# First full kernel: conditioned GRU, gated linear scan, LSTM-like cell and top-2 expert layer in raw Bass

A Trainium2 kernel in raw Bass, reviewed for correctness before it was run.

## The reference

~~~python
import numpy as np
import jax
import jax.numpy as jnp
def _softmax(x, axis=-1):
    return jax.nn.softmax(x, axis=axis)
def _gelu(x):
    return jax.nn.gelu(x, approximate=True)
def _silu(x):
    return jax.nn.silu(x)
def _sigmoid(x):
    return jax.nn.sigmoid(x)
def _layernorm(x, axis=-1, eps=1e-05):
    m = jnp.mean(x, axis=axis, keepdims=True)
    v = jnp.var(x, axis=axis, keepdims=True)
    return (x - m) / jnp.sqrt(v + eps)
def _scatter_add(tgt, idx, src, axis=0):
    return tgt.at[idx].add(src)
def _segment_sum(src, seg, n):
    return jax.ops.segment_sum(src, seg, n)
kernel_name = 'mk_cond_resid_d4_seqx_r4_9261a8'
def setup_inputs(seed: int=0):
    np.random.seed(seed)
    _w = jnp.asarray
    def _rec_inputs():
        import jax
        import jax.numpy as jnp
        _rk = jax.random.key(seed)
        x = 4.136e-05 + 0.9999 * jax.random.normal(jax.random.fold_in(_rk, 1), (8, 256, 256), jnp.float32)
        _lenS = 256 - jax.random.randint(jax.random.fold_in(_rk, 7), (8,), 0, max(1, 256 // 4) + 1, jnp.int32)
        _lenS2 = 256 - jax.random.randint(jax.random.fold_in(_rk, 8), (8,), 0, max(1, 256 // 4) + 1, jnp.int32)
        cond_1024 = -0.00608245 + 1.00131 * jax.random.normal(jax.random.fold_in(_rk, 11), (8, 256), jnp.float32)
        return (x, cond_1024)
    x, cond_1024 = _rec_inputs()
    def _L0_cond_setup():
        import jax, jax.numpy as jnp
        import numpy as np
        B, T, D_IN, V_IN, E = (64, 128, 256, 256, 256)
        key = jax.random.key(seed)
        ks = jax.random.split(key, 16)
        s = 0.01
        return {'video': jax.random.normal(ks[0], (B, V_IN), jnp.float32), 'seq': jax.random.normal(ks[1], (B, T, D_IN), jnp.float32), 'W_z': jax.random.normal(ks[2], (D_IN, E), jnp.float32) * s, 'U_z': jax.random.normal(ks[3], (E, E), jnp.float32) * s, 'C_z': jax.random.normal(ks[4], (V_IN, E), jnp.float32) * s, 'b_z': jnp.zeros((E,), jnp.float32), 'W_r': jax.random.normal(ks[5], (D_IN, E), jnp.float32) * s, 'U_r': jax.random.normal(ks[6], (E, E), jnp.float32) * s, 'C_r': jax.random.normal(ks[7], (V_IN, E), jnp.float32) * s, 'b_r': jnp.zeros((E,), jnp.float32), 'W': jax.random.normal(ks[8], (D_IN, E), jnp.float32) * s, 'U': jax.random.normal(ks[9], (E, E), jnp.float32) * s, 'C': jax.random.normal(ks[10], (V_IN, E), jnp.float32) * s, 'b': jnp.zeros((E,), jnp.float32)}
    _L0_cond_all = _L0_cond_setup()
    _L0_cond_in = {k: v for k, v in _L0_cond_all.items() if k in ('W_z', 'U_z', 'C_z', 'b_z', 'W_r', 'U_r', 'C_r', 'b_r', 'W', 'U', 'C', 'b')}
    del _L0_cond_all
    def _L1_cond_setup():
        import jax, jax.numpy as jnp
        import numpy as np
        EPS = 1e-08
        key = jax.random.key(seed)
        ks = jax.random.split(key, 8)
        B, S, D, H = (8, 512, 256, 256)
        scale = 1.0 / np.sqrt(D)
        return {'input_seq': jax.random.normal(ks[0], (B, S, D), dtype=jnp.float32), 'initial_hidden': jax.random.normal(ks[1], (B, H), dtype=jnp.float32), 'W_f': jax.random.normal(ks[2], (H, D), dtype=jnp.float32) * scale, 'b_f': jnp.zeros((H,), dtype=jnp.float32), 'W_i': jax.random.normal(ks[3], (H, D), dtype=jnp.float32) * scale, 'b_i': jnp.zeros((H,), dtype=jnp.float32), 'W_h': jax.random.normal(ks[4], (H, D), dtype=jnp.float32) * scale, 'b_h': jnp.zeros((H,), dtype=jnp.float32)}
    _L1_cond_all = _L1_cond_setup()
    _L1_cond_in = {k: v for k, v in _L1_cond_all.items() if k in ('W_f', 'b_f', 'W_i', 'b_i', 'W_h', 'b_h')}
    del _L1_cond_all
    def _L2_cond_setup():
        import jax, jax.numpy as jnp
        import numpy as np
        B, L, D_IN, D = (64, 128, 256, 256)
        key = jax.random.key(seed)
        k1, k2, k3, k4, k5 = jax.random.split(key, 5)
        x = jax.random.normal(k1, (B, L, D_IN), dtype=jnp.float32)
        Wk = jax.random.normal(k2, (D_IN, 3 * D), dtype=jnp.float32) * (1.0 / np.sqrt(D_IN))
        Wr = jax.random.normal(k3, (D, 3 * D), dtype=jnp.float32) * (1.0 / np.sqrt(D))
        c0 = jax.random.normal(k4, (B, D), dtype=jnp.float32)
        h0 = jax.random.normal(k5, (B, D), dtype=jnp.float32)
        return {'x': x, 'Wk': Wk, 'Wr': Wr, 'c0': c0, 'h0': h0}
    _L2_cond_all = _L2_cond_setup()
    _L2_cond_in = {k: v for k, v in _L2_cond_all.items() if k in ('Wk', 'Wr')}
    del _L2_cond_all
    def _L3_cond_setup():
        import jax, jax.numpy as jnp
        import numpy as np
        NUM_EXPERTS = 4
        TOP_K = 2
        key = jax.random.key(seed)
        ks = jax.random.split(key, 16)
        B, L, D, E, H = (8, 192, 256, NUM_EXPERTS, 1024)
        s = 0.02
        return {'context_c': jax.random.normal(ks[0], (B, L, D), jnp.float32), 'time_cond': jax.random.normal(ks[1], (B, D), jnp.float32), 'gate_w': jax.random.normal(ks[2], (3 * D, E), jnp.float32) * s, 'gate_b': jnp.zeros((E,), jnp.float32), 'time_w': jax.random.normal(ks[3], (D, 2 * E), jnp.float32) * s, 'time_b': jnp.zeros((2 * E,), jnp.float32), 'ew1': jax.random.normal(ks[4], (E, D, H), jnp.float32) * s, 'eb1': jnp.zeros((E, H), jnp.float32), 'ew2': jax.random.normal(ks[5], (E, H, D), jnp.float32) * s, 'eb2': jnp.zeros((E, D), jnp.float32), 'sw1': jax.random.normal(ks[6], (D, H), jnp.float32) * s, 'sb1': jnp.zeros((H,), jnp.float32), 'sw2': jax.random.normal(ks[7], (H, D), jnp.float32) * s, 'sb2': jnp.zeros((D,), jnp.float32)}
    _L3_cond_all = _L3_cond_setup()
    _L3_cond_in = {k: v for k, v in _L3_cond_all.items() if k in ('gate_w', 'gate_b', 'time_w', 'time_b', 'ew1', 'eb1', 'ew2', 'eb2', 'sw1', 'sb1', 'sw2', 'sb2')}
    del _L3_cond_all
    return {'x': x, 'cond_1024': cond_1024, 'L0_cond_W_z': _L0_cond_in['W_z'], 'L0_cond_U_z': _L0_cond_in['U_z'], 'L0_cond_C_z': _L0_cond_in['C_z'], 'L0_cond_b_z': _L0_cond_in['b_z'], 'L0_cond_W_r': _L0_cond_in['W_r'], 'L0_cond_U_r': _L0_cond_in['U_r'], 'L0_cond_C_r': _L0_cond_in['C_r'], 'L0_cond_b_r': _L0_cond_in['b_r'], 'L0_cond_W': _L0_cond_in['W'], 'L0_cond_U': _L0_cond_in['U'], 'L0_cond_C': _L0_cond_in['C'], 'L0_cond_b': _L0_cond_in['b'], 'L1_cond_W_f': _L1_cond_in['W_f'], 'L1_cond_b_f': _L1_cond_in['b_f'], 'L1_cond_W_i': _L1_cond_in['W_i'], 'L1_cond_b_i': _L1_cond_in['b_i'], 'L1_cond_W_h': _L1_cond_in['W_h'], 'L1_cond_b_h': _L1_cond_in['b_h'], 'L2_cond_Wk': _L2_cond_in['Wk'], 'L2_cond_Wr': _L2_cond_in['Wr'], 'L3_cond_gate_w': _L3_cond_in['gate_w'], 'L3_cond_gate_b': _L3_cond_in['gate_b'], 'L3_cond_time_w': _L3_cond_in['time_w'], 'L3_cond_time_b': _L3_cond_in['time_b'], 'L3_cond_ew1': _L3_cond_in['ew1'], 'L3_cond_eb1': _L3_cond_in['eb1'], 'L3_cond_ew2': _L3_cond_in['ew2'], 'L3_cond_eb2': _L3_cond_in['eb2'], 'L3_cond_sw1': _L3_cond_in['sw1'], 'L3_cond_sb1': _L3_cond_in['sb1'], 'L3_cond_sw2': _L3_cond_in['sw2'], 'L3_cond_sb2': _L3_cond_in['sb2']}
def reference(x, cond_1024, L0_cond_W_z, L0_cond_U_z, L0_cond_C_z, L0_cond_b_z, L0_cond_W_r, L0_cond_U_r, L0_cond_C_r, L0_cond_b_r, L0_cond_W, L0_cond_U, L0_cond_C, L0_cond_b, L1_cond_W_f, L1_cond_b_f, L1_cond_W_i, L1_cond_b_i, L1_cond_W_h, L1_cond_b_h, L2_cond_Wk, L2_cond_Wr, L3_cond_gate_w, L3_cond_gate_b, L3_cond_time_w, L3_cond_time_b, L3_cond_ew1, L3_cond_eb1, L3_cond_ew2, L3_cond_eb2, L3_cond_sw1, L3_cond_sb1, L3_cond_sw2, L3_cond_sb2):
    import jax
    import jax.numpy as jnp
    def _L0_cond_ref(video, seq, W_z, U_z, C_z, b_z, W_r, U_r, C_r, b_r, W, U, C, b):
        import jax, jax.numpy as jnp
        import numpy as np
        B, T, D_IN, V_IN, E = (64, 128, 256, 256, 256)
        vz = video @ C_z + b_z
        vr = video @ C_r + b_r
        vh = video @ C + b
        xz = jnp.einsum('btd,de->bte', seq, W_z)
        xr = jnp.einsum('btd,de->bte', seq, W_r)
        xh = jnp.einsum('btd,de->bte', seq, W)
        def step(h, xs):
            xzt, xrt, xht = xs
            z = jax.nn.sigmoid(xzt + h @ U_z + vz)
            r = jax.nn.sigmoid(xrt + h @ U_r + vr)
            hh = jnp.tanh(xht + r * h @ U + vh)
            h_new = (1.0 - z) * h + z * hh
            return (h_new, h_new)
        h0 = jnp.zeros((seq.shape[0], U.shape[0]), seq.dtype)
        xs = (jnp.swapaxes(xz, 0, 1), jnp.swapaxes(xr, 0, 1), jnp.swapaxes(xh, 0, 1))
        _, out_t = jax.lax.scan(step, h0, xs)
        return jnp.swapaxes(out_t, 0, 1)
    def _L1_cond_ref(input_seq, initial_hidden, W_f, b_f, W_i, b_i, W_h, b_h):
        import jax, jax.numpy as jnp
        import numpy as np
        EPS = 1e-08
        forget_gate = jax.nn.sigmoid(jnp.einsum('bsd,hd->bsh', input_seq, W_f) + b_f)
        input_gate = jax.nn.sigmoid(jnp.einsum('bsd,hd->bsh', input_seq, W_i) + b_i)
        gate_sum = forget_gate + input_gate + EPS
        forget_norm = forget_gate / gate_sum
        input_norm = input_gate / gate_sum
        candidate = jnp.einsum('bsd,hd->bsh', input_seq, W_h) + b_h
        new_info = input_norm * candidate
        log_ret = jnp.log(forget_norm + EPS)
        log_cumprod = jnp.cumsum(log_ret, axis=1)
        B, _, H = log_cumprod.shape
        padded = jnp.concatenate([jnp.zeros((B, 1, H), dtype=log_cumprod.dtype), log_cumprod], axis=1)
        scaling = jnp.exp(log_cumprod[:, -1:, :] - padded[:, :-1, :])
        hidden = jnp.cumsum(scaling * new_info, axis=1)
        hidden = hidden + jnp.exp(log_cumprod) * initial_hidden[:, None, :]
        return hidden
    def _L2_cond_ref(x, Wk, Wr, c0, h0):
        import jax, jax.numpy as jnp
        import numpy as np
        B, L, D_IN, D = (64, 128, 256, 256)
        x_proj = jnp.einsum('bli,ig->blg', x, Wk)
        def step(carry, xp_t):
            c, h = carry
            gates = xp_t + h @ Wr
            f, o, g = jnp.split(gates, 3, axis=-1)
            sf = jax.nn.sigmoid(f)
            c_new = c * sf + (1.0 - sf) * jnp.tanh(g)
            h_new = jax.nn.sigmoid(o) * jnp.tanh(c_new)
            return ((c_new, h_new), h_new)
        _, hs = jax.lax.scan(step, (c0, h0), jnp.swapaxes(x_proj, 0, 1))
        return jnp.swapaxes(hs, 0, 1)
    def _L3_cond_ref(context_c, time_cond, gate_w, gate_b, time_w, time_b, ew1, eb1, ew2, eb2, sw1, sb1, sw2, sb2):
        import jax, jax.numpy as jnp
        import numpy as np
        NUM_EXPERTS = 4
        TOP_K = 2
        B, L, D = context_c.shape
        E, K = (NUM_EXPERTS, TOP_K)
        L_head = L_wrist = L // 3
        head = context_c[:, :L_head]
        wrist = context_c[:, L_head:L_head + L_wrist]
        proprio = context_c[:, L_head + L_wrist:]
        full_agg = context_c.mean(axis=1)
        hp_agg = jnp.concatenate([head, proprio], axis=1).mean(axis=1)
        wp_agg = jnp.concatenate([wrist, proprio], axis=1).mean(axis=1)
        gate_in = jnp.concatenate([full_agg, hp_agg, wp_agg], axis=-1)
        gate_logits = gate_in @ gate_w + gate_b
        mod = jax.nn.silu(time_cond) @ time_w + time_b
        scale, shift = jnp.split(mod, 2, axis=-1)
        gate_logits = gate_logits * (1.0 + scale) + shift
        gate_scores = jax.nn.softmax(gate_logits, axis=-1)
        topk_w, topk_i = jax.lax.top_k(gate_scores, K)
        topk_w = topk_w / (topk_w.sum(axis=-1, keepdims=True) + 1e-08)
        onehot = (topk_i[..., None] == jnp.arange(E)[None, None, :]).astype(context_c.dtype)
        w_be = jnp.sum(topk_w[..., None] * onehot, axis=1)
        mask = np.ones((E, L), dtype=np.float32)
        mask[1, L_head:L_head + L_wrist] = 0.0
        mask[2, :L_head] = 0.0
        mask = jnp.asarray(mask)
        out = jnp.zeros_like(context_c)
        for e in range(E):
            h = jax.nn.gelu(context_c @ ew1[e] + eb1[e], approximate=True)
            y = h @ ew2[e] + eb2[e]
            out = out + w_be[:, e][:, None, None] * mask[e][None, :, None] * y
        shared = jax.nn.gelu(context_c @ sw1 + sb1, approximate=True) @ sw2 + sb2
        return out + shared
    x = x + _L0_cond_ref(cond_1024, x, L0_cond_W_z, L0_cond_U_z, L0_cond_C_z, L0_cond_b_z, L0_cond_W_r, L0_cond_U_r, L0_cond_C_r, L0_cond_b_r, L0_cond_W, L0_cond_U, L0_cond_C, L0_cond_b)
    x = x + _L1_cond_ref(x, cond_1024, L1_cond_W_f, L1_cond_b_f, L1_cond_W_i, L1_cond_b_i, L1_cond_W_h, L1_cond_b_h)
    x = x + _L2_cond_ref(x, L2_cond_Wk, L2_cond_Wr, cond_1024, cond_1024)
    x = x + _L3_cond_ref(x, cond_1024, L3_cond_gate_w, L3_cond_gate_b, L3_cond_time_w, L3_cond_time_b, L3_cond_ew1, L3_cond_eb1, L3_cond_ew2, L3_cond_eb2, L3_cond_sw1, L3_cond_sb1, L3_cond_sw2, L3_cond_sb2)
    return x
_drawn_inputs = setup_inputs
def setup_inputs(seed=0):
    import zlib
    import numpy as np
    out = dict(_drawn_inputs(seed))
    spreads = {'L0_cond_b_z': (0.0, 2.0),
     'L0_cond_b_r': (0.0, 2.0),
     'L0_cond_b': (0.0, 0.1),
     'L1_cond_b_f': (0.0, 2.0),
     'L1_cond_b_i': (0.0, 2.0),
     'L1_cond_b_h': (0.0, 2.0),
     'L3_cond_gate_b': (0.0, 0.1),
     'L3_cond_time_b': (0.0, 0.1),
     'L3_cond_eb1': (0.0, 0.372),
     'L3_cond_eb2': (0.0, 0.1),
     'L3_cond_sb1': (0.0, 0.1),
     'L3_cond_sb2': (0.0, 0.1)}
    factors = {'L0_cond_W_z': 7.08,
     'L0_cond_U_z': 44.523,
     'L0_cond_C_z': 8.0,
     'L0_cond_W_r': 24.781,
     'L0_cond_U_r': 64.0,
     'L0_cond_C_r': 29.16,
     'L0_cond_U': 4.033,
     'L1_cond_W_f': 5.573,
     'L1_cond_W_i': 5.311,
     'L1_cond_W_h': 2.859}
    for name, (base, spread) in spreads.items():
        noise = np.random.default_rng([zlib.crc32(name.encode()), seed]).standard_normal(out[name].shape)
        drawn = base * np.exp(spread * noise) if base else spread * noise
        out[name] = jnp.asarray(drawn.astype(out[name].dtype))
    for name, factor in factors.items():
        out[name] = (out[name] * factor).astype(out[name].dtype)
    return out
~~~

## The kernel

A first version; none has passed the check yet.

The kernel runs all four residual layers on one core and keeps the activations in SBUF throughout, transposed so that features lie on partitions and tokens run as t*8+b. Large matmuls use fp16 hi/lo splits of operands, with weights pre-scaled by 64, to keep close to fp32 accuracy. Recurrent steps seed PSUM with the stored input projection through a scaled identity and then accumulate the hidden-state products. Hand-placed semaphores order five engine programs, while GpSimd splits the later weights in the background and the expert layer streams tokens in four tiles of 512.

~~~python
from contextlib import ExitStack
import concourse.bass as bass
from concourse import mybir
F32 = mybir.dt.float32
F16 = mybir.dt.float16
ACT = mybir.ActivationFunctionType
ALU = mybir.AluOpType
AX_X = mybir.AxisListType.X
P = 128
B, T, D = 8, 256, 256
K = D // P
TOK = B * T
SPLIT_SCALE = 64.0
UNSCALE = 1.0 / SPLIT_SCALE
EPS = 1e-8
E = 4
HID = 1024
FC = HID // P
NT = 512
TT = NT // B
N_TILES = TOK // NT
SUB = NT // P
UNROLL = 4
L_HEAD = T // 3
L_PROPRIO = T - 2 * L_HEAD
STAGE = 1024
N_STAGE = 2
WK_PIECE = 2 * -(-K * 3 * D // STAGE)
N_BLOCKS = (E + 1) * FC
def build(nc, xT, condT, w0, u0, c0, b0, w1, b1, wk, wr, gate_w, time_w, small_b, eb1, eb2,
          ew1, ew2, ident, bsel, lower, mask_tok, mask_col, out):
    with ExitStack() as ctx:
        def sb(name, shape, dt=F32):
            return ctx.enter_context(nc.sbuf_tensor(name, shape, dt))
        def sem(name):
            return ctx.enter_context(nc.semaphore(name))
        X = sb("X", [P, K, TOK])
        XS = sb("XS", [P, 2 * K * TOK], F16)
        Xh = XS[:, 0:K * TOK].rearrange("p (k n) -> p k n", k=K)
        Xl = XS[:, K * TOK:2 * K * TOK].rearrange("p (k n) -> p k n", k=K)
        bufD = XS[:, :].bitcast(F32).rearrange("p (k n) -> p k n", k=K)
        pre = sb("pre", [P, 3 * K * TOK])
        pre16 = pre[:, :].bitcast(F16)
        PREh = pre16[:, 0:T * 48].rearrange("p (t c) -> p t c", c=48)
        PREl = pre16[:, T * 48:2 * T * 48].rearrange("p (t c) -> p t c", c=48)
        bufA, bufB, bufC = (pre[:, i * K * TOK:(i + 1) * K * TOK].rearrange("p (k n) -> p k n", k=K)
                            for i in range(3))
        preproj = sb("preproj", [P, NT])
        G = pre[:, 0:2 * NT].rearrange("p (s n) -> p s n", s=2)
        Gh = pre16[:, 4 * NT:6 * NT].rearrange("p (s n) -> p s n", s=2)
        Gl = pre16[:, 6 * NT:8 * NT].rearrange("p (s n) -> p s n", s=2)
        ACC = pre[:, 4 * NT:4 * NT + SUB * D].rearrange("p (s n) -> p s n", s=SUB)
        stage = sb("stage", [P, N_STAGE, STAGE])
        W0h, W0l = sb("W0h", [P, K, 3 * D], F16), sb("W0l", [P, K, 3 * D], F16)
        U0h, U0l = sb("U0h", [P, K, 3 * D], F16), sb("U0l", [P, K, 3 * D], F16)
        W1h, W1l = sb("W1h", [P, K, 3 * D], F16), sb("W1l", [P, K, 3 * D], F16)
        Wkh, Wkl = W0h, W0l
        Wrh, Wrl = sb("Wrh", [P, K, 3 * D], F16), sb("Wrl", [P, K, 3 * D], F16)
        E1h, E1l = sb("E1h", [P, E + 1, K * HID], F16), sb("E1l", [P, E + 1, K * HID], F16)
        E2h, E2l = sb("E2h", [P, E + 1, FC * D], F16), sb("E2l", [P, E + 1, FC * D], F16)
        I = sb("I", [P, P], F32)
        I64 = sb("I64", [P, P], F16)
        cond = sb("cond", [P, K, B])
        v0 = sb("v0", [P, 3 * K, B])
        b0s = sb("b0s", [P, 3 * K])
        b1s = sb("b1s", [P, 3 * K])
        eb1s = sb("eb1s", [P, (E + 1) * FC])
        hh_ = sb("h_hi", [P, K * B], F16)
        hl_ = sb("h_lo", [P, K * B], F16)
        h32 = sb("h32", [P, K * B])
        rhh, rhl, rh32 = sb("rh_hi", [P, K * B], F16), sb("rh_lo", [P, K * B], F16), sb("rh32", [P, K * B])
        gr, gz, gh = sb("gr", [P, K * B]), sb("gz", [P, K * B]), sb("gh", [P, K * B])
        nah, zh = sb("nah", [P, K * B]), sb("zh", [P, K * B])
        zeros, eps, mark = sb("zeros", [P, T]), sb("eps", [P, 1]), sb("mark", [P, 8])
        cell, tcell = sb("cell", [P, K * B]), sb("tcell", [P, K * B])
        sgc, silu = sb("sgc", [P, K, B]), sb("silu", [P, K, B])
        gws = sb("gws", [P, 3 * K, E])
        tws = sb("tws", [P, K, 2 * E])
        sbb = sb("sbb", [B, 3 * E])
        seg = sb("seg", [P, 3, K * B])
        agg = sb("agg", [P, 3, K * B])
        lg, mod, ex, sc = sb("lg", [B, E]), sb("mod", [B, 2 * E]), sb("ex", [B, E]), sb("sc", [B, E])
        mx, sm, rs = sb("mx", [B, 1]), sb("sm", [B, 1]), sb("rs", [B, 1])
        g3, q3, low = sb("g3", [B, E, E]), sb("q3", [B, E, E]), sb("low", [B, E * E])
        rank, sel5 = sb("rank", [B, E]), sb("sel5", [B, E + 1])
        bs = sb("bs", [B, P])
        mtok, wtok = sb("mtok", [P, T * B // P, E]), sb("wtok", [P, T * B // P, E])
        mcol = sb("mcol", [E + 1, TOK], F16)
        wc = sb("wc", [E + 1, P])
        wch, wcl = sb("wch", [E + 1, P], F16), sb("wcl", [E + 1, P], F16)
        wcolh, wcoll = (pre16[0:E + 1, (4 + i) * TOK:(5 + i) * TOK] for i in range(2))
        eb2s, eb2h, eb2l = sb("eb2s", [E + 1, D]), sb("eb2h", [E + 1, D], F16), sb("eb2l", [E + 1, D], F16)
        bank = [ctx.enter_context(nc.psum_tensor(f"bank{i}", [P, 512], F32)) for i in range(8)]
        in_w0, in_u0, in_small, in_late = sem("in_w0"), sem("in_u0"), sem("in_small"), sem("in_late")
        in_x = [sem(f"in_x{i}") for i in range(N_TILES)]
        staged = [sem(f"staged{i}") for i in range(N_STAGE)]
        stage_free = sem("stage_free")
        late_split = sem("late_split")
        out_done = sem("out_done")
        dve_step, pool_step, act_step = sem("dve_step"), sem("pool_step"), sem("act_step")
        w0_ready, u0_ready, x0_split = sem("w0_ready"), sem("u0_ready"), sem("x0_split")
        v_psum, v_ready, p0_psum, p0_free = (sem(n) for n in (
            "v_psum", "v_ready", "p0_psum", "p0_free"))
        r_psum, z_psum, hh_psum = sem("r_psum"), sem("z_psum"), sem("hh_psum")
        r_sig, z_sig, hh_tanh = sem("r_sig"), sem("z_sig"), sem("hh_tanh")
        rh_hi_ready, rh_32_ready, rh_lo_ready = sem("rh_hi_ready"), sem("rh_32_ready"), sem("rh_lo_ready")
        nah_ready, zh_ready = sem("nah_ready"), sem("zh_ready")
        h_hi_ready, h_32_ready, h_lo_ready = sem("h_hi_ready"), sem("h_32_ready"), sem("h_lo_ready")
        x1_added = sem("x1_added")
        x1_split, p1_psum, p1_free = sem("x1_split"), sem("p1_psum"), sem("p1_free")
        gates1, logs1, lc1, exps1, elc1 = (sem(n) for n in ("gates1", "logs1", "lc1", "exps1", "elc1"))
        norm1 = sem("norm1")
        x2_split, p2_psum, p2_hi, p2_free = sem("x2_split"), sem("p2_psum"), sem("p2_hi"), sem("p2_free")
        g_psum, f_psum, o_psum = sem("g_psum"), sem("f_psum"), sem("o_psum")
        g_tanh, f_sig, o_sig, c_tanh = sem("g_tanh"), sem("f_sig"), sem("o_sig"), sem("c_tanh")
        d_ready, m_ready, c_ready = sem("d_ready"), sem("m_ready"), sem("c_ready")
        s_hi_ready, s_32_ready, s_lo_ready = sem("s_hi_ready"), sem("s_32_ready"), sem("s_lo_ready")
        x3_added = sem("x3_added")
        x3_split, silu_ready, agg_ready, gate_psum = (sem(n) for n in (
            "x3_split", "silu_ready", "agg_ready", "gate_psum"))
        sgc_ready, mx_ready, ex_ready, sel_ready, wsel_psum, w_ready = (sem(n) for n in (
            "sgc_ready", "mx_ready", "ex_ready", "sel_ready", "wsel_psum", "w_ready"))
        up_psum, gelu_ready, gh_ready, gl_ready, down_done, y_psum, y_free, out_ready = (sem(n) for n in (
            "up_psum", "gelu_ready", "gh_ready", "gl_ready", "down_done", "y_psum", "y_free", "out_ready"))
        block = ctx.enter_context(nc.Block())
        flat = lambda t: t[:, :, :].rearrange("p a n -> p (a n)")
        pieces = []
        for src, hi, lo, n in ((w1, flat(W1h), flat(W1l), K * 3 * D), (wr, flat(Wrh), flat(Wrl), K * 3 * D),
                               (wk, flat(Wkh), flat(Wkl), K * 3 * D),
                               (ew1, flat(E1h), flat(E1l), (E + 1) * K * HID),
                               (ew2, flat(E2h), flat(E2l), (E + 1) * FC * D)):
            for a in range(0, n, STAGE):
                m = min(STAGE, n - a)
                pieces.append((src[:, a:a + m], hi[:, a:a + m], lo[:, a:a + m], m))
        stage_u0 = pre[:, 0:K * 3 * D]
        stage_w0 = pre[:, K * 3 * D:2 * K * 3 * D]
        stage_c0 = stage[:, :, :].rearrange("p s n -> p (s n)")[:, 0:K * 3 * D].rearrange("p (k n) -> p k n", k=K)
        @block.sync
        def _(sp):
            sp.dma_start(stage_w0, w0).then_inc(in_w0, 16)
            for i in range(N_TILES):
                cols = slice(i * NT, (i + 1) * NT)
                sp.dma_start(X[:, :, cols], xT[:, :, cols]).then_inc(in_x[i], 16)
                if i == 0:
                    for dst, src in ((cond[:, :, :], condT), (b0s[:, :], b0), (I[:, :], ident)):
                        sp.dma_start(dst, src).then_inc(in_small, 16)
                    sp.dma_start(stage_c0, c0).then_inc(in_small, 16)
                    sp.dma_start(stage_u0, u0).then_inc(in_u0, 16)
            for dst, src in ((b1s[:, :], b1), (eb1s[:, :], eb1), (eb2s[:, :], eb2), (gws[:, :, :], gate_w),
                             (tws[:, :, :], time_w), (sbb[:, :], small_b), (low[:, :], lower), (bs[:, :], bsel),
                             (mtok[:, :, :], mask_tok), (mcol[:, :], mask_col)):
                sp.dma_start(dst, src).then_inc(in_late, 16)
            sp.wait_ge(v_psum, 1)
            for n, (src, _, _, m) in enumerate(pieces):
                if n >= N_STAGE:
                    sp.wait_ge(stage_free, n - N_STAGE + 1)
                sp.dma_start(stage[:, n % N_STAGE, 0:m], src).then_inc(staged[n % N_STAGE], 16)
            with sp.Fori(0, N_TILES) as st:
                for s in range(SUB):
                    sp.wait_ge(out_ready, st * SUB + (s + 1))
                    sp.dma_start(out[:, bass.ds(st * TT + s * (P // B), P // B), :].rearrange("b t d -> t b d"),
                                 ACC[:, s, :]).then_inc(out_done, 16)
            sp.wait_ge(out_done, 16 * N_TILES * SUB + 16)
        @block.gpsimd
        def _(pool):
            for n, (_, hi, lo, m) in enumerate(pieces):
                src = stage[:, n % N_STAGE, 0:m]
                pool.wait_ge(staged[n % N_STAGE], 16 * (n // N_STAGE + 1))
                nc.gpsimd.tensor_scalar(src, src, SPLIT_SCALE, 1.0, ALU.mult, ALU.mult).then_inc(pool_step, 1)
                pool.wait_ge(pool_step, 2 * n + 1)
                if n == WK_PIECE:
                    pool.wait_ge(p0_psum, N_TILES * 3 * K)
                nc.gpsimd.tensor_copy(hi, src).then_inc(pool_step, 1)
                pool.wait_ge(pool_step, 2 * n + 2)
                nc.gpsimd.tensor_tensor(lo, src, hi, ALU.subtract).then_inc(stage_free, 1)
        def products(out_ap, wh, wl, ah, al, m, start):
            cols = slice(m * P, (m + 1) * P)
            for k in range(K):
                for n, (w, a) in enumerate(((wh, ah), (wl, ah), (wh, al))):
                    last = nc.tensor.matmul(out_ap, w[:, k, cols], a[:, k], start=start and k == 0 and n == 0,
                                            stop=k == K - 1 and n == 2)
            return last
        def halves(t):
            return t[:, :].rearrange("p (k b) -> p k b", k=K)
        def gate_products(psum, wh, wl, a, gate, part):
            last = None
            for m in range(K):
                for k in range(K):
                    cols = slice((gate * K + m) * P, (gate * K + m + 1) * P)
                    for w in ((wh, wl) if part == "hi" else (wh,)):
                        last = nc.tensor.matmul(psum[:, m * B:(m + 1) * B], w[:, k, cols], a[:, k * B:(k + 1) * B],
                                                start=False, stop=part == "lo" and m == K - 1 and k == K - 1,
                                                skip_group_check=True)
            return last
        def seed(psum, t, gate):
            for n, part in enumerate((PREh, PREl)):
                src = part[:, bass.ds(t, 1), gate * K * B:(gate + 1) * K * B].rearrange("p t c -> p (t c)")
                nc.tensor.matmul(psum[:, 0:K * B], I64[:, :], src, start=n == 0, stop=False, skip_group_check=True)
        @block.tensor
        def _(pe):
            pe.wait_ge(in_small, 64)
            for g in range(3 * K):
                for k in range(K):
                    last = nc.tensor.matmul(bank[7][:, g * B:(g + 1) * B], stage_c0[:, k, g * P:(g + 1) * P],
                                            cond[:, k, :], start=k == 0, stop=k == K - 1)
            last.then_inc(v_psum, 1)
            pe.wait_ge(w0_ready, 1)
            for i in range(N_TILES):
                pe.wait_ge(x0_split, i + 1)
                for g in range(3 * K):
                    n = i * 3 * K + g
                    if n >= 2:
                        pe.wait_ge(p0_free, n - 1)
                    cols = slice(i * NT, (i + 1) * NT)
                    products(bank[n % 2][:, :], W0h, W0l, Xh[:, :, cols], Xl[:, :, cols], g, True).then_inc(p0_psum, 1)
            R, Z, H = bank[2], bank[3], bank[4]
            pe.wait_ge(p0_free, N_TILES * 3 * K)
            pe.wait_ge(u0_ready, 1)
            with pe.Fori(0, T - UNROLL + 1, UNROLL) as t0:
                for u in range(UNROLL):
                    t = t0 + u
                    seed(R, t, 0)
                    seed(Z, t, 1)
                    pe.wait_ge(h_hi_ready, t + 1)
                    gate_products(R, U0h, U0l, hh_, 0, "hi")
                    pe.wait_ge(h_lo_ready, t + 1)
                    gate_products(R, U0h, U0l, hl_, 0, "lo").then_inc(r_psum, 1)
                    gate_products(Z, U0h, U0l, hh_, 1, "hi")
                    gate_products(Z, U0h, U0l, hl_, 1, "lo").then_inc(z_psum, 1)
                    seed(H, t, 2)
                    pe.wait_ge(rh_hi_ready, t + 1)
                    gate_products(H, U0h, U0l, rhh, 2, "hi")
                    pe.wait_ge(rh_lo_ready, t + 1)
                    gate_products(H, U0h, U0l, rhl, 2, "lo").then_inc(hh_psum, 1)
                    pe.wait_ge(z_sig, t + 1)
            pe.wait_ge(stage_free, 2)
            for i in range(N_TILES):
                pe.wait_ge(x1_split, i + 1)
                for g in range(3 * K):
                    n = i * 3 * K + g
                    if n >= 2:
                        pe.wait_ge(p1_free, n - 1)
                    cols = slice(i * NT, (i + 1) * NT)
                    products(bank[n % 2][:, :], W1h, W1l, Xh[:, :, cols], Xl[:, :, cols], g, True).then_inc(p1_psum, 1)
            pe.wait_ge(stage_free, 6)
            for i in range(N_TILES):
                pe.wait_ge(x2_split, i + 1)
                for g in range(3 * K):
                    n = i * 3 * K + g
                    if n >= 2:
                        pe.wait_ge(p2_free, n - 1)
                    cols = slice(i * NT, (i + 1) * NT)
                    products(bank[n % 2][:, :], Wkh, Wkl, Xh[:, :, cols], Xl[:, :, cols], g, True).then_inc(p2_psum, 1)
            Fb, Ob, Gb = bank[2], bank[3], bank[4]
            pe.wait_ge(p2_free, N_TILES * 3 * K)
            with pe.Fori(0, T - UNROLL + 1, UNROLL) as t0:
                for u in range(UNROLL):
                    t = t0 + u
                    seed(Gb, t, 2)
                    seed(Fb, t, 0)
                    seed(Ob, t, 1)
                    pe.wait_ge(s_hi_ready, t + 1)
                    gate_products(Gb, Wrh, Wrl, hh_, 2, "hi")
                    pe.wait_ge(s_lo_ready, t + 1)
                    gate_products(Gb, Wrh, Wrl, hl_, 2, "lo").then_inc(g_psum, 1)
                    gate_products(Fb, Wrh, Wrl, hh_, 0, "hi")
                    gate_products(Fb, Wrh, Wrl, hl_, 0, "lo").then_inc(f_psum, 1)
                    gate_products(Ob, Wrh, Wrl, hh_, 1, "hi")
                    gate_products(Ob, Wrh, Wrl, hl_, 1, "lo").then_inc(o_psum, 1)
                    pe.wait_ge(o_sig, t + 1)
            pe.wait_ge(in_late, 160)
            pe.wait_ge(silu_ready, 1)
            for k in range(K):
                nc.tensor.matmul(bank[7][0:B, 0:2 * E], silu[:, k, :], tws[:, k, :], start=k == 0, stop=k == K - 1)
            pe.wait_ge(agg_ready, 1)
            for a in range(3):
                for k in range(K):
                    last = nc.tensor.matmul(bank[6][0:B, 0:E], agg[:, a, k * B:(k + 1) * B], gws[:, a * K + k, :],
                                            start=a == 0 and k == 0, stop=a == 2 and k == K - 1)
            last.then_inc(gate_psum, 1)
            pe.wait_ge(sel_ready, 1)
            nc.tensor.matmul(bank[7][:, 0:E], bs[:, :], sel5[:, 0:E], start=True, stop=True)
            nc.tensor.matmul(bank[6][0:E + 1, 0:P], sel5[:, :], bs[:, :], start=True, stop=True).then_inc(wsel_psum, 1)
            pe.wait_ge(w_ready, 1)
            pe.wait_ge(stage_free, len(pieces))
            def up(st, n):
                e, f = divmod(n, FC)
                if n >= 2:
                    pe.wait_ge(gelu_ready, st * N_BLOCKS + (n - 1))
                for k in range(K):
                    cols = slice(k * HID + f * P, k * HID + (f + 1) * P)
                    for j, (w, a) in enumerate(((E1h, Xh), (E1l, Xh), (E1h, Xl))):
                        last = nc.tensor.matmul(bank[n % 2][:, :], w[:, e, cols], a[:, k, bass.ds(st * NT, NT)],
                                                start=k == 0 and j == 0, stop=k == K - 1 and j == 2)
                last.then_inc(up_psum, 1)
            def down(st, n):
                e, f = divmod(n, FC)
                if f == 0:
                    pe.wait_ge(y_free, st * ((E + 1) * SUB) + (e * SUB + 1))
                pe.wait_ge(gh_ready, st * N_BLOCKS + (n + 1))
                for part, weights in ((Gh, (E2h, E2l)), (Gl, (E2h,))):
                    if part is Gl:
                        pe.wait_ge(gl_ready, st * N_BLOCKS + (n + 2))
                    for s in range(SUB):
                        for w in weights:
                            last = nc.tensor.matmul(bank[2 + s][:, 0:D], part[:, n % 2, s * P:(s + 1) * P],
                                                    w[:, e, f * D:(f + 1) * D], start=f == 0 and w is E2h and part is Gh,
                                                    stop=False, skip_group_check=True)
                last.then_inc(down_done, 1)
            def residual(st):
                for s in range(SUB):
                    tok = bass.ds(st * NT + s * P, P)
                    for k in range(K):
                        for part in (Xh, Xl):
                            nc.tensor.matmul(bank[2 + s][:, k * P:(k + 1) * P], part[:, k, tok], I64[:, :],
                                             start=False, stop=False, skip_group_check=True)
                    for w, eb in ((wcolh, eb2h), (wcoll, eb2h), (wcolh, eb2l)):
                        nc.tensor.matmul(bank[2 + s][:, 0:D], w[:, tok], eb[:, :], start=False, stop=False,
                                         skip_group_check=True)
            with pe.Fori(0, N_TILES) as st:
                up(st, 0)
                for n in range(N_BLOCKS):
                    if n + 1 < N_BLOCKS:
                        up(st, n + 1)
                    if n == N_BLOCKS - 1:
                        residual(st)
                    down(st, n)
        def tile_view(ap):
            return ap.rearrange("p (t b) -> p t b", b=B)
        @block.scalar
        def _(act):
            nc.scalar.preload_act_table(ACT.Sigmoid)
            with act.Fori(0, T - UNROLL + 1, UNROLL) as t0:
                for u in range(UNROLL):
                    t = t0 + u
                    act.wait_ge(r_psum, t + 1)
                    nc.scalar.activation(gr[:, :], bank[2][:, 0:K * B], ACT.Sigmoid, scale=UNSCALE).then_inc(r_sig, 1)
                    act.wait_ge(z_psum, t + 1)
                    nc.scalar.activation(gz[:, :], bank[3][:, 0:K * B], ACT.Sigmoid, scale=UNSCALE).then_inc(z_sig, 1)
                    act.wait_ge(hh_psum, t + 1)
                    nc.scalar.activation(gh[:, :], bank[4][:, 0:K * B], ACT.Tanh, scale=UNSCALE).then_inc(hh_tanh, 1)
            act.wait_ge(in_late, 160)
            for i in range(N_TILES):
                for g in range(3 * K):
                    n = i * 3 * K + g
                    act.wait_ge(p1_psum, n + 1)
                    dst = (bufA, bufB, bufC)[g // K][:, g % K, i * NT:(i + 1) * NT]
                    nc.scalar.activation(dst, bank[n % 2][:, :], ACT.Sigmoid if g < 2 * K else ACT.Identity,
                                         bias=b1s[:, g:g + 1], scale=UNSCALE).then_inc(p1_free, 1)
            nc.scalar.activation(sgc[:, :, :], cond[:, :, :], ACT.Sigmoid).then_inc(sgc_ready, 1)
            act.wait_ge(norm1, 1)
            nc.scalar.activation(bufA[:, :, :], bufA[:, :, :], ACT.Ln, bias=eps[:, 0:1]).then_inc(logs1, 1)
            act.wait_ge(lc1, K * B)
            nc.scalar.activation(bufA[:, :, 0:B], bufC[:, :, TOK - B:TOK], ACT.Exp).then_inc(exps1, 1)
            for k in range(K):
                for b in range(B):
                    nc.scalar.activation(tile_view(bufA[:, k, :])[:, 1:T, b], tile_view(bufC[:, k, :])[:, 0:T - 1, b],
                                         ACT.Exp, bias=bufC[:, k, TOK - B + b:TOK - B + b + 1], scale=-1.0)\
                        .then_inc(exps1, 1)
            nc.scalar.activation(bufD[:, :, :], bufC[:, :, :], ACT.Exp).then_inc(elc1, 1)
            for n in range(N_TILES * 3 * K):
                i, g = divmod(n, 3 * K)
                act.wait_ge(p2_psum, n + 1)
                nc.scalar.activation(PREh[:, i * TT:(i + 1) * TT, g * B:(g + 1) * B], tile_view(bank[n % 2][:, :]),
                                     ACT.Identity, scale=UNSCALE).then_inc(p2_hi, 1)
            nc.scalar.preload_act_table(ACT.Sigmoid)
            with act.Fori(0, T - UNROLL + 1, UNROLL) as t0:
                for u in range(UNROLL):
                    t = t0 + u
                    act.wait_ge(g_psum, t + 1)
                    nc.scalar.activation(gh[:, :], bank[4][:, 0:K * B], ACT.Tanh, scale=UNSCALE).then_inc(g_tanh, 1)
                    act.wait_ge(f_psum, t + 1)
                    nc.scalar.activation(gr[:, :], bank[2][:, 0:K * B], ACT.Sigmoid, scale=UNSCALE).then_inc(f_sig, 1)
                    act.wait_ge(o_psum, t + 1)
                    nc.scalar.activation(gz[:, :], bank[3][:, 0:K * B], ACT.Sigmoid, scale=UNSCALE).then_inc(o_sig, 1)
                    act.wait_ge(c_ready, t + 2)
                    nc.scalar.activation(tcell[:, :], cell[:, :], ACT.Tanh).then_inc(c_tanh, 1)
            act.wait_ge(mx_ready, 1)
            nc.scalar.activation(ex[:, :], lg[:, :], ACT.Exp, bias=mx[:, 0:1]).then_inc(ex_ready, 1)
            nc.scalar.preload_act_table(ACT.Gelu_apprx_tanh)
            with act.Fori(0, N_TILES) as st:
                for n in range(N_BLOCKS):
                    act.wait_ge(up_psum, st * N_BLOCKS + (n + 1))
                    if n >= 2:
                        act.wait_ge(gl_ready, st * N_BLOCKS + n)
                    else:
                        act.wait_ge(gl_ready, st * N_BLOCKS + 1)
                    nc.scalar.activation(G[:, n % 2, :], bank[n % 2][:, :], ACT.Gelu_apprx_tanh,
                                         bias=eb1s[:, n:n + 1], scale=UNSCALE).then_inc(gelu_ready, 1)
        @block.vector
        def _(dve):
            steps = [0]
            def then_wait(ins):
                steps[0] += 1
                ins.then_inc(dve_step, 1)
                dve.wait_ge(dve_step, steps[0])
            def split(src, hi, lo, done, scale=None):
                if scale is None:
                    then_wait(nc.vector.tensor_copy(hi, src))
                    nc.vector.tensor_tensor(lo, src, hi, ALU.subtract).then_inc(done, 1)
                else:
                    then_wait(nc.vector.tensor_scalar(hi, src, scale, None, ALU.mult))
                    nc.vector.scalar_tensor_tensor(lo, src, scale, hi, ALU.mult, ALU.subtract).then_inc(done, 1)
            nc.vector.memset(zeros[:, :], 0.0)
            nc.vector.memset(eps[:, :], EPS).then_inc(dve_step, 1)
            steps[0] += 1
            for n, (begun, count) in enumerate(((x1_added, 1), (x3_added, 1), (gl_ready, 1), (down_done, 1),
                                                (y_free, 1), (out_done, 16))):
                nc.vector.memset(mark[:, n:n + 1], 0.0).then_inc(begun, count)
            nc.vector.memset(h32[:, :], 0.0).then_inc(h_32_ready, 1)
            nc.vector.memset(hh_[:, :], 0.0).then_inc(h_hi_ready, 1)
            nc.vector.memset(hl_[:, :], 0.0).then_inc(h_lo_ready, 1)
            dve.wait_ge(in_w0, 16)
            split(stage_w0, flat(W0h), flat(W0l), w0_ready, SPLIT_SCALE)
            for i in range(N_TILES):
                dve.wait_ge(in_x[i], 16)
                cols = slice(i * NT, (i + 1) * NT)
                split(X[:, :, cols], Xh[:, :, cols], Xl[:, :, cols], x0_split)
                if i == 0:
                    dve.wait_ge(in_u0, 16)
                    split(stage_u0, flat(U0h), flat(U0l), u0_ready, SPLIT_SCALE)
            dve.wait_ge(in_small, 64)
            nc.vector.tensor_scalar(I64[:, :], I[:, :], SPLIT_SCALE, None, ALU.mult).then_inc(v_ready, 1)
            dve.wait_ge(v_psum, 1)
            then_wait(nc.vector.tensor_tensor(v0[:, :, :], bank[7][:, 0:3 * K * B].rearrange("p (g b) -> p g b", b=B),
                                              b0s[:, :, None].broadcast_to([P, 3 * K, B]), ALU.add))
            dve.wait_ge(u0_ready, 1)
            for n in range(N_TILES * 3 * K):
                i, g = divmod(n, 3 * K)
                hi = PREh[:, i * TT:(i + 1) * TT, g * B:(g + 1) * B]
                lo = PREl[:, i * TT:(i + 1) * TT, g * B:(g + 1) * B]
                v = v0[:, g:g + 1, :].broadcast_to([P, TT, B])
                dve.wait_ge(p0_psum, n + 1)
                nc.vector.scalar_tensor_tensor(hi, tile_view(bank[n % 2][:, :]), UNSCALE, v, ALU.mult, ALU.add)
                if n:
                    dve.wait_ge(p0_free, n)
                then_wait(nc.vector.scalar_tensor_tensor(tile_view(preproj[:, :]), tile_view(bank[n % 2][:, :]),
                                                         UNSCALE, v, ALU.mult, ALU.add))
                nc.vector.tensor_tensor(lo, tile_view(preproj[:, :]), hi, ALU.subtract).then_inc(p0_free, 1)
            with dve.Fori(0, T - UNROLL + 1, UNROLL) as t0:
                for u in range(UNROLL):
                    t = t0 + u
                    dve.wait_ge(r_sig, t + 1)
                    nc.vector.tensor_tensor(rhh[:, :], gr[:, :], h32[:, :], ALU.mult).then_inc(rh_hi_ready, 1)
                    nc.vector.tensor_tensor(rh32[:, :], gr[:, :], h32[:, :], ALU.mult).then_inc(rh_32_ready, 1)
                    dve.wait_ge(rh_32_ready, t + 1)
                    nc.vector.tensor_tensor(rhl[:, :], rh32[:, :], rhh[:, :], ALU.subtract).then_inc(rh_lo_ready, 1)
                    dve.wait_ge(z_sig, t + 1)
                    nc.vector.scalar_tensor_tensor(nah[:, :], gz[:, :], 1.0, h32[:, :], ALU.subtract, ALU.mult)\
                        .then_inc(nah_ready, 1)
                    dve.wait_ge(hh_tanh, t + 1)
                    nc.vector.tensor_tensor(zh[:, :], gz[:, :], gh[:, :], ALU.mult).then_inc(zh_ready, 1)
                    dve.wait_ge(zh_ready, t + 1)
                    nc.vector.tensor_tensor(hh_[:, :], zh[:, :], nah[:, :], ALU.subtract).then_inc(h_hi_ready, 1)
                    dve.wait_ge(x1_added, t + 1)
                    nc.vector.tensor_tensor(h32[:, :], zh[:, :], nah[:, :], ALU.subtract).then_inc(h_32_ready, 1)
                    dve.wait_ge(h_32_ready, t + 2)
                    nc.vector.tensor_tensor(hl_[:, :], h32[:, :], hh_[:, :], ALU.subtract).then_inc(h_lo_ready, 1)
                    xs = X[:, :, bass.ds(t * B, B)]
                    nc.vector.tensor_tensor(xs, xs, halves(h32), ALU.add).then_inc(x1_added, 1)
            dve.wait_ge(x1_added, T + 1)
            for i in range(N_TILES):
                cols = slice(i * NT, (i + 1) * NT)
                split(X[:, :, cols], Xh[:, :, cols], Xl[:, :, cols], x1_split)
            dve.wait_ge(p1_free, N_TILES * 3 * K)
            A_, B_, C_, D_ = (x[:, :, :] for x in (bufA, bufB, bufC, bufD))
            then_wait(nc.vector.scalar_tensor_tensor(D_, A_, EPS, B_, ALU.add, ALU.add))
            then_wait(nc.vector.reciprocal(D_, D_))
            nc.vector.tensor_tensor(A_, A_, D_, ALU.mult).then_inc(norm1, 1)
            then_wait(nc.vector.tensor_tensor(B_, B_, D_, ALU.mult))
            then_wait(nc.vector.tensor_tensor(B_, B_, C_, ALU.mult))
            def cumsum(dst, src, done):
                for k in range(K):
                    for b in range(B):
                        nc.vector.tensor_tensor_scan(tile_view(dst[:, k, :])[:, :, b], tile_view(src[:, k, :])[:, :, b],
                                                     zeros[:, :], 0.0, ALU.add, ALU.add).then_inc(done, 1)
            dve.wait_ge(logs1, 1)
            cumsum(bufC, bufA, lc1)
            dve.wait_ge(exps1, 1 + K * B)
            then_wait(nc.vector.tensor_tensor(B_, B_, A_, ALU.mult))
            cumsum(bufA, bufB, lc1)
            dve.wait_ge(elc1, 1)
            for k in range(K):
                d = tile_view(bufD[:, k, :])
                ins = nc.vector.tensor_tensor(d, d, cond[:, k:k + 1, :].broadcast_to([P, T, B]), ALU.mult)
            dve.wait_ge(lc1, 2 * K * B)
            then_wait(ins)
            then_wait(nc.vector.tensor_tensor(A_, A_, D_, ALU.add))
            then_wait(nc.vector.tensor_tensor(X[:, :, :], X[:, :, :], A_, ALU.add))
            for i in range(N_TILES):
                cols = slice(i * NT, (i + 1) * NT)
                split(X[:, :, cols], Xh[:, :, cols], Xl[:, :, cols], x2_split)
            dve.wait_ge(sgc_ready, 1)
            nc.vector.tensor_tensor(silu[:, :, :], sgc[:, :, :], cond[:, :, :], ALU.mult).then_inc(silu_ready, 1)
            for n in range(N_TILES * 3 * K):
                i, g = divmod(n, 3 * K)
                dve.wait_ge(p2_hi, n + 1)
                nc.vector.scalar_tensor_tensor(PREl[:, i * TT:(i + 1) * TT, g * B:(g + 1) * B], tile_view(bank[n % 2][:, :]),
                                               UNSCALE, PREh[:, i * TT:(i + 1) * TT, g * B:(g + 1) * B],
                                               ALU.mult, ALU.subtract).then_inc(p2_free, 1)
            nc.vector.tensor_copy(halves(cell), cond[:, :, :]).then_inc(c_ready, 1)
            nc.vector.tensor_copy(halves(hh_), cond[:, :, :]).then_inc(s_hi_ready, 1)
            dve.wait_ge(s_hi_ready, 1)
            nc.vector.tensor_tensor(halves(hl_), cond[:, :, :], halves(hh_), ALU.subtract).then_inc(s_lo_ready, 1)
            with dve.Fori(0, T - UNROLL + 1, UNROLL) as t0:
                for u in range(UNROLL):
                    t = t0 + u
                    dve.wait_ge(c_ready, t + 1)
                    dve.wait_ge(g_tanh, t + 1)
                    nc.vector.tensor_tensor(nah[:, :], cell[:, :], gh[:, :], ALU.subtract).then_inc(d_ready, 1)
                    dve.wait_ge(d_ready, t + 1)
                    dve.wait_ge(f_sig, t + 1)
                    nc.vector.tensor_tensor(zh[:, :], gr[:, :], nah[:, :], ALU.mult).then_inc(m_ready, 1)
                    dve.wait_ge(m_ready, t + 1)
                    nc.vector.tensor_tensor(cell[:, :], zh[:, :], gh[:, :], ALU.add).then_inc(c_ready, 1)
                    dve.wait_ge(o_sig, t + 1)
                    dve.wait_ge(c_tanh, t + 1)
                    nc.vector.tensor_tensor(hh_[:, :], gz[:, :], tcell[:, :], ALU.mult).then_inc(s_hi_ready, 1)
                    dve.wait_ge(x3_added, t + 1)
                    nc.vector.tensor_tensor(h32[:, :], gz[:, :], tcell[:, :], ALU.mult).then_inc(s_32_ready, 1)
                    dve.wait_ge(s_32_ready, t + 1)
                    nc.vector.tensor_tensor(hl_[:, :], h32[:, :], hh_[:, :], ALU.subtract).then_inc(s_lo_ready, 1)
                    xs = X[:, :, bass.ds(t * B, B)]
                    nc.vector.tensor_tensor(xs, xs, halves(h32), ALU.add).then_inc(x3_added, 1)
            dve.wait_ge(x3_added, T + 1)
            for i in range(N_TILES):
                cols = slice(i * NT, (i + 1) * NT)
                split(X[:, :, cols], Xh[:, :, cols], Xl[:, :, cols], x3_split)
            for k in range(K):
                for s, (a, z) in enumerate(((0, L_HEAD), (L_HEAD, 2 * L_HEAD), (2 * L_HEAD, T))):
                    ins = nc.vector.tensor_reduce(seg[:, s, k * B:(k + 1) * B],
                                                  X[:, k, a * B:z * B].rearrange("p (t b) -> p b t", b=B),
                                                  AX_X, ALU.add)
            dve.wait_ge(in_late, 160)
            then_wait(ins)
            nc.vector.tensor_tensor(agg[:, 1, :], seg[:, 0, :], seg[:, 2, :], ALU.add)
            then_wait(nc.vector.tensor_tensor(agg[:, 2, :], seg[:, 1, :], seg[:, 2, :], ALU.add))
            then_wait(nc.vector.tensor_tensor(agg[:, 0, :], agg[:, 1, :], seg[:, 1, :], ALU.add))
            nc.vector.tensor_scalar(agg[:, 0, :], agg[:, 0, :], 1.0 / T, None, ALU.mult)
            nc.vector.tensor_scalar(agg[:, 1:3, :], agg[:, 1:3, :], 1.0 / (L_HEAD + L_PROPRIO), None, ALU.mult)\
                .then_inc(agg_ready, 1)
            dve.wait_ge(gate_psum, 1)
            then_wait(nc.vector.tensor_tensor(mod[:, :], bank[7][0:B, 0:2 * E], sbb[:, E:3 * E], ALU.add))
            then_wait(nc.vector.tensor_tensor(lg[:, :], bank[6][0:B, 0:E], sbb[:, 0:E], ALU.add))
            then_wait(nc.vector.scalar_tensor_tensor(lg[:, :], mod[:, 0:E], 1.0, lg[:, :], ALU.add, ALU.mult))
            then_wait(nc.vector.tensor_tensor(lg[:, :], lg[:, :], mod[:, E:2 * E], ALU.add))
            then_wait(nc.vector.reduce_max(mx[:, :], lg[:, :], AX_X))
            nc.vector.tensor_scalar(mx[:, :], mx[:, :], -1.0, None, ALU.mult).then_inc(mx_ready, 1)
            dve.wait_ge(ex_ready, 1)
            then_wait(nc.vector.reduce_sum(sm[:, :], ex[:, :], AX_X))
            then_wait(nc.vector.reciprocal(rs[:, :], sm[:, :]))
            then_wait(nc.vector.tensor_scalar(sc[:, :], ex[:, :], rs[:, 0:1], None, ALU.mult))
            scj = sc[:, None, :].broadcast_to([B, E, E])
            sce = sc[:, :, None].broadcast_to([B, E, E])
            then_wait(nc.vector.tensor_tensor(g3[:, :, :], scj, sce, ALU.is_gt))
            then_wait(nc.vector.tensor_tensor(q3[:, :, :], scj, sce, ALU.is_equal))
            then_wait(nc.vector.tensor_tensor(q3[:, :, :], q3[:, :, :], low[:, :].rearrange("p (e j) -> p e j", e=E), ALU.mult))
            then_wait(nc.vector.tensor_tensor(g3[:, :, :], g3[:, :, :], q3[:, :, :], ALU.add))
            then_wait(nc.vector.reduce_sum(rank[:, :], g3[:, :, :], AX_X))
            then_wait(nc.vector.scalar_tensor_tensor(sel5[:, 0:E], rank[:, :], 1.5, sc[:, :], ALU.is_lt, ALU.mult))
            then_wait(nc.vector.reduce_sum(sm[:, :], sel5[:, 0:E], AX_X))
            then_wait(nc.vector.tensor_scalar(sm[:, :], sm[:, :], EPS, None, ALU.add))
            then_wait(nc.vector.reciprocal(rs[:, :], sm[:, :]))
            then_wait(nc.vector.tensor_scalar(sel5[:, 0:E], sel5[:, 0:E], rs[:, 0:1], None, ALU.mult))
            nc.vector.memset(sel5[:, E:E + 1], 1.0).then_inc(sel_ready, 1)
            dve.wait_ge(wsel_psum, 1)
            wp = bank[7][:, None, 0:E].broadcast_to([P, TOK // P, E])
            nc.vector.tensor_tensor(wtok[:, :, :], wp, mtok[:, :, :], ALU.mult)
            then_wait(nc.vector.tensor_copy(wc[:, :], bank[6][0:E + 1, 0:P]))
            then_wait(nc.vector.tensor_copy(wch[:, :], wc[:, :]))
            then_wait(nc.vector.tensor_tensor(wcl[:, :], wc[:, :], wch[:, :], ALU.subtract))
            for src, dst in ((wch, wcolh), (wcl, wcoll)):
                nc.vector.tensor_tensor(dst.rearrange("p (a n) -> p a n", n=P),
                                        src[:, None, :].broadcast_to([E + 1, TOK // P, P]),
                                        mcol[:, :].rearrange("p (a n) -> p a n", n=P), ALU.mult)
            split(eb2s[:, :], eb2h[:, :], eb2l[:, :], w_ready, SPLIT_SCALE)
            def expert_rows(st, e):
                dve.wait_ge(down_done, st * N_BLOCKS + ((e + 1) * FC + 1))
                if e == 0:
                    dve.wait_ge(out_done, st * (16 * SUB) + 16)
                else:
                    dve.wait_ge(y_free, st * ((E + 1) * SUB) + (e * SUB + 1))
                for s in range(SUB):
                    rows, acc = bank[2 + s][:, 0:D], ACC[:, s, :]
                    w = wtok[:, bass.ds(st * SUB + s, 1), min(e, E - 1)]
                    if e == 0:
                        nc.vector.tensor_scalar(acc, rows, w, None, ALU.mult).then_inc(y_free, 1)
                    elif e < E:
                        nc.vector.scalar_tensor_tensor(acc, rows, w, acc, ALU.mult, ALU.add).then_inc(y_free, 1)
                    else:
                        nc.vector.scalar_tensor_tensor(acc, rows, UNSCALE, acc, ALU.mult, ALU.add).then_inc(y_free, 1)
                if e == E:
                    dve.wait_ge(y_free, st * ((E + 1) * SUB) + ((E + 1) * SUB + 1))
                    nc.vector.memset(mark[:, 7:8], 0.0).then_inc(out_ready, SUB)
            with dve.Fori(0, N_TILES) as st:
                for n in range(N_BLOCKS):
                    dve.wait_ge(gelu_ready, st * N_BLOCKS + (n + 1))
                    dve.wait_ge(down_done, st * N_BLOCKS + max(n, 1))
                    nc.vector.tensor_copy(Gh[:, n % 2, :], G[:, n % 2, :]).then_inc(gh_ready, 1)
                    dve.wait_ge(gh_ready, st * N_BLOCKS + (n + 1))
                    nc.vector.tensor_tensor(Gl[:, n % 2, :], G[:, n % 2, :], Gh[:, n % 2, :], ALU.subtract)\
                        .then_inc(gl_ready, 1)
                    if n % FC == 0 and n:
                        expert_rows(st, n // FC - 1)
                expert_rows(st, E)
def kernel(**inputs):
    import numpy as np
    import concourse.bacc as bacc
    from concourse.bass_utils import run_bass_kernel_spmd as run
    g = {n: np.asarray(a) for n, a in inputs.items()}
    def halves_first(w):
        return w.reshape(K, P, -1).transpose(1, 0, 2)
    def columns(*bs):
        return np.concatenate(bs).reshape(-1, P).T
    def gates(*ws):
        return halves_first(np.concatenate(ws, axis=1)).reshape(P, -1)
    c = lambda n: g["L0_cond_" + n]
    f = lambda n: g["L1_cond_" + n]
    m = lambda n: g["L3_cond_" + n]
    t = np.arange(T)
    mask = np.ones((E, T), np.float32)
    mask[1, L_HEAD:2 * L_HEAD] = 0.0
    mask[2, :L_HEAD] = 0.0
    by_row = mask.reshape(E, TOK // P, P // B, 1).repeat(B, axis=3).reshape(E, TOK // P, P)
    arrays = {
        "xT": g["x"].transpose(2, 1, 0).reshape(K, P, TOK).transpose(1, 0, 2),
        "condT": halves_first(g["cond_1024"].T),
        "w0": gates(c("W_r"), c("W_z"), c("W")),
        "u0": gates(c("U_r"), c("U_z"), c("U")),
        "c0": gates(c("C_r"), c("C_z"), c("C")).reshape(P, K, 3 * D),
        "b0": columns(c("b_r"), c("b_z"), c("b")),
        "w1": gates(f("W_f").T, f("W_i").T, f("W_h").T),
        "b1": columns(f("b_f"), f("b_i"), f("b_h")),
        "wk": gates(g["L2_cond_Wk"]),
        "wr": gates(g["L2_cond_Wr"]),
        "gate_w": m("gate_w").reshape(3 * K, P, E).transpose(1, 0, 2),
        "time_w": halves_first(m("time_w")),
        "small_b": np.broadcast_to(np.concatenate([m("gate_b"), m("time_b")]), (B, 3 * E)),
        "eb1": columns(m("eb1").ravel(), m("sb1")),
        "eb2": np.concatenate([m("eb2"), m("sb2")[None]]),
        "ew1": np.concatenate([m("ew1"), m("sw1")[None]]).reshape(E + 1, K, P, HID).transpose(2, 0, 1, 3).reshape(P, -1),
        "ew2": np.concatenate([m("ew2"), m("sw2")[None]]).reshape(E + 1, FC, P, D).transpose(2, 0, 1, 3).reshape(P, -1),
        "ident": np.eye(P, dtype=np.float32),
        "bsel": (np.arange(P)[None] % B == np.arange(B)[:, None]).astype(np.float32),
        "lower": np.broadcast_to(np.tril(np.ones((E, E), np.float32), -1).reshape(1, E * E), (B, E * E)),
        "mask_tok": by_row.transpose(2, 1, 0) * np.float32(UNSCALE),
        "mask_col": np.concatenate([by_row.reshape(E, TOK), np.ones((1, TOK), np.float32)]).astype(np.float16),
    }
    nc = bacc.Bacc("TRN2", target_bir_lowering=False, num_devices=1)
    arrays = {n: np.ascontiguousarray(a) for n, a in arrays.items()}
    aps = {n: nc.dram_tensor("in_" + n, a.shape, mybir.dt.from_np(a.dtype), kind="ExternalInput").ap()
           for n, a in arrays.items()}
    out = nc.dram_tensor("out_0", (B, T, D), F32, kind="ExternalOutput").ap()
    build(nc, **aps, out=out)
    r = run(nc, [{"in_" + n: a for n, a in arrays.items()}], core_ids=[0])
    return r.results[0]["out_0"]
~~~

## The check

The check is the build for the chip, then a run in the instruction-level simulator with its race detector on. The run must end, and the outputs must be finite and agree with the reference within bounds. The ways it can end:

A. it passes
B. a data race: two accesses to the same memory (SBUF, PSUM or DRAM) that nothing orders, a PSUM bank conflict among them
C. a semaphore race: a wait that different increments can meet, or an increment or clear that is not ordered with a wait and can change what the wait sees
D. deadlock or hang: instructions wait on each other for ever, whether the build finds the cycle, the simulator stops, or the run times out
E. NaN or inf turns up in an output or on the way
F. wrong values: finite, but they differ from the reference by more than the check allows
G. a read of memory that was never written or still holds another tile's data, or an access out of bounds
H. the build refuses the kernel: no space, an operand or instruction that the hardware rules do not allow, or a check of the builder such as low-precision accumulation
I. the chip stops the program with an error

## The review, before the run

**Space.** The big buffers (X, XS, pre, preproj, stage, and the W, U, E1 and E2 pairs) take 198,656 bytes per partition. The small ones take about 12.2 KB. The total is about 210.9 KB of roughly 213.0 KB usable, so it fits with little slack. PSUM is eight tensors of one bank each.

**Overlays in `pre`.** `stage_u0`/`stage_w0` are consumed before PRE is written (`dve.wait_ge(u0_ready, 1)`). bufA/B/C are written by ACT only after `p1_psum`, when PE has finished every seed. In the expert phase, in fp32 columns, G is 0:1024, Gh/Gl 1024:2048, ACC 2048:3072 and wcol 4096:6144, so they are disjoint. `bufD` over Xh/Xl is guarded by `p1_free` 24, then by `x2_split`. `Wkh = W0h` is guarded by `pool.wait_ge(p0_psum, N_TILES * 3 * K)` at piece 4, which is the first wk piece.

**Staging.** There are 26 pieces and two slots. SP waits `stage_free` n-1 before refilling. PE waits for 2 (w1), 6 (wr, wk) and 26. `stage_c0` is protected by `v_psum`.

**GRU loop.**
- R and Z are reseeded after `z_sig` t+1. H is reseeded after `h_lo_ready`, which implies the tanh read of bank 4.
- `hh_` and `hl_` are overwritten after `hh_tanh`, so PE has finished reading them.
- `h32` is protected by `x1_added`: one from the mark, then t+2 after step t.
- DVE reads of fresh DVE results follow a semaphore on that instruction or on a later DVE one.

**Layer 1.**
- `lc1` reaches 16, then 32. `exps1` reaches 17.
- The scaling exponent is lc_last minus the previous lc, so it does not overflow. Ln receives the 1e-8 bias.

**LSTM loop.**
- `c_ready` starts at 1, and ACT waits t+2.
- PE ends each step on `o_sig`, by which time ACT has read all three banks.
- `cell` is rewritten only after the previous `c_tanh`.

**Expert loop.**
- `up(n)` waits `gelu_ready` n-1, which frees bank n%2.
- `gl_ready` and `down_done` start at 1. ACT waiting for n and DVE waiting for max(n,1) both mean block n-2 is finished.
- Across trips, st*40+1 equals the previous trip's last count.
- `y_free` rises 20 per trip, and `down` at f==0 waits e*4+1.
- At n=8 DVE has already produced gh/gl 8 before it waits for `down(7)`, so there is no cycle.
- `out_done` starts at 16 and rises 64 per trip. Each wait equals everything issued so far, ending at 272. Several DMAs share it, but no wait accepts a partial total.

**PSUM.** Each seed or `down` start covers all columns later accumulated (0:16 or 0:256). The six groups in bank 7 open and close one after another. As the Trainium skill's PSUM page describes, a start clears the bits of the bank but not its data, so finished groups survive. ACT and DVE share banks 0/1 in the layer 2 projection, serialised by `p2_hi`. `down` never sets stop, but it uses `skip_group_check`.

**Layout and maths.**
- Gate orders r,z,h and f,o,g match their concatenations.
- `r * h @ U` is (r*h)@U in the reference, as coded.
- Token masks, rank ties through `lower`, 85/85/86 segments, the 1/64 folded into `mask_tok`, and bias plus residual in the shared expert's group all agree.
- The fp16 ranges are safe: the largest scaled weights are about 200.

**Least trusted.** The builder-facing forms deserve the least trust:
- the store pairs a `[16, 8, 256]` DRAM view with `ACC[:, s, :]` of `[128, 256]`;
- `w = wtok[:, bass.ds(st * SUB + s, 1), ...]` is a per-partition scalar at a register-held address;
- `then_inc(begun, count)` raises a semaphore by 16 from a compute instruction, one that DMAs later share;
- `seed` merges a size-one dynamic dimension whose stride is 48.

Element counts match in each, and no stated rule forbids these forms outright. The skill's DMA page does ask for a semaphore at zero at first DMA use. `out_done` is not at zero, but its DVE increment is ordered before every DMA that uses it.

Chances: A 0.56, B 0.08, C 0.06, D 0.04, E 0.01, F 0.06, G 0.02, H 0.16, I 0.01

Forecast: A

## The result

The version passed the check.

## Why

No earlier try and no run with a part left out is shown. The pass says that the race detector found nothing unordered and that the values are accurate enough. That each line below is needed is read from the code; the slips are not run.

**PSUM banks in the recurrences.** In the GRU, PE seeds banks 2 and 3 for the next step before it meets any wait of that step. Bank 2 is already covered by `rh_hi_ready`, which follows `r_sig`. What protects bank 3 is `pe.wait_ge(z_sig, t + 1)` at the end of the step. Without it, `seed(Z, t, 1)` could write bank 3 while ACT still read it. Bank 4 needs no such wait, because `h_lo_ready` follows the tanh read. The second loop seeds all three banks at once and ends on `o_sig`, ACT's last PSUM read of the step.

**Operands that PE reads.** `hh_` is written after `hh_tanh` in the GRU, and after `o_sig` in the second loop. Both come after PE's last product with the old state. In the GRU the earlier `z_sig` wait already proves this; in the second loop, writing `hh_` before the `o_sig` and `c_tanh` waits could race with the matmuls.

**Fresh DVE results.** `nah_ready` has no waiter. `nah` is safe because `zh` is issued after it on the same in-order engine and `dve.wait_ge(zh_ready, t + 1)` precedes the first read. Swapping `nah` and `zh` without moving the wait would remove that cover.

**Counts that start at one.** The `mark` memsets give `x1_added`, `x3_added`, `gl_ready`, `down_done` and `y_free` a first 1, and `out_done` a first 16. DVE waits `x1_added` for 1 at t=0, before the instruction that next raises it. DVE also waits `down_done` for 1 at block 0, before the first `down` has input. Without the marks both would wait for ever.

**Expert loop.** `down_done` at n means downs 0 to n-2 are done, so Gh slot n%2 is free. `gl_ready` at n says the same for G. At block 8 DVE writes both halves first and only then waits for `down_done` 9, which is `down(7)`. PE needs `gl_ready` 9 for that, raised at block 7. `down(8)` waits for `y_free` 5, which is the mark plus four row groups. Each trip adds 40, 40 and 20, as the factors of `st` say.

**Shared bytes.** `Wkh, Wkl = W0h, W0l` holds because piece 4 is the first wk piece and GpSimd waits there for 24 in `p0_psum`. A piece list that put wk earlier, with the old `WK_PIECE`, could overwrite weights in use. `bufD` lies on Xh/Xl and is first written after `p1_free` 24.

**Numbers.** The split weights and `I64` carry the factor 64 (`c0`, `gate_w` and `time_w` stay unscaled fp32), and every reader of their products applies `UNSCALE`, in `wtok` through `mask_tok`. Residual and weighted biases join only the shared expert's group, so they are added once. The scan exponent is the last log sum minus an earlier one, at most about zero, so Exp does not overflow.

The builder accepted the dynamic scalar operand, the `[16, 8, 256]` store view and the increment of 16 from a memset. The error margin, and the distance of the expert scores from a tie, are not shown.

## On a chip

No chip run is shown. The Trainium skill's DMA page asks that a DMA's semaphore be 0 at its first DMA use, and the code gives `out_done` 16 from a memset first; the simulator's pass does not settle that, nor whether the chip's activation tables keep the same error over 256 recurrent steps.

## The review in hindsight

The forecast was right. Its strongest support was working the expert loop with numbers. "At n=8 DVE has already produced gh/gl 8 before it waits for `down(7)`, so there is no cycle" closes the likeliest deadlock, and the `y_free` count of 20 per trip closes reuse of banks 2 to 5. The overlay ranges in fp32 columns closed the other large risk.

Two steps were thinner than the rest. "DVE reads of fresh DVE results follow a semaphore on that instruction or on a later DVE one" quotes no line. `nah`, whose own semaphore nobody waits on, should have been named beside `zh_ready`. Also, `preproj` appears only in the space sum. Its reuse over 24 products rests on `dve.wait_ge(p0_free, n)`, which the review does not mention. Both places hold.

The 0.16 on a build refusal went to operand forms that no stated rule forbids outright. That was fair caution for a first version, and the build accepted them.

## What to carry to other kernels

In a hand-synchronised kernel, write down for each semaphore its starting value, its rise per trip and the value each wait asks for, then check the first trip, the second trip and the last wait. For each PSUM bank that is seeded early, find the wait that proves the other engine's last read is over. Where two tensors share bytes, check that the guard's index still matches the order of the list it indexes.
